# A change to a kernel

A Trainium2 kernel in Tile for eight cores. Each change is traced through the code before it is run; then its result is given, and at the end why.

## The inputs

From the reference program:

~~~python
kernel_name = 'mk_adaln_ffn_d1_seqx_r2_c54201'
_drawn_inputs = setup_float32
def setup_float32(seed: int=0):
    np.random.seed(seed)
    _w = jnp.asarray
    def _rec_inputs():
        import jax
        import jax.numpy as jnp
        _rk = jax.random.key(0)
        x = -0.000125 + 0.9999 * jax.random.normal(jax.random.fold_in(_rk, 1), (8, 512, 1024), jnp.float32)
        _lenS = 512 - jax.random.randint(jax.random.fold_in(_rk, 7), (8,), 0, max(1, 512 // 4) + 1, jnp.int32)
        _lenS2 = 512 - jax.random.randint(jax.random.fold_in(_rk, 8), (8,), 0, max(1, 512 // 4) + 1, jnp.int32)
        cond_2048 = 0.000782532 + 0.100527 * jax.random.normal(jax.random.fold_in(_rk, 11), (8, 1024), jnp.float32)
        return (x, cond_2048)
    x, cond_2048 = _rec_inputs()
    def _L0_cond_setup():
        import jax, jax.numpy as jnp
        import numpy as np
        key = jax.random.key(0)
        k1, k2, k3 = jax.random.split(key, 3)
        B, L, D, K = (4, 2048, 1024, 4)
        x = jax.random.normal(k1, (B, L, D), dtype=jnp.float32)
        w = jax.random.normal(k2, (K, 1, D), dtype=jnp.float32) * 0.1
        b = jax.random.normal(k3, (D,), dtype=jnp.float32) * 0.1
        return {'x': x, 'w': w, 'b': b}
    _L0_cond_all = _L0_cond_setup()
    _L0_cond_in = {k: v for k, v in _L0_cond_all.items() if k in ('b',)}
    del _L0_cond_all
    def _L0_ffn_setup():
        import jax, jax.numpy as jnp
        import numpy as np
        B, S, H, E = (2, 2048, 1024, 8)
        key = jax.random.key(0)
        k1, k2, k3 = jax.random.split(key, 3)
        x = jax.random.normal(k1, (B, S, H), dtype=jnp.float32)
        w_router = jax.random.normal(k2, (E, H), dtype=jnp.float32) * (1.0 / np.sqrt(H))
        w_experts = jax.random.normal(k3, (E, H, H), dtype=jnp.float32) * (1.0 / np.sqrt(H))
        return {'x': x, 'w_router': w_router, 'w_experts': w_experts}
    _L0_ffn_all = _L0_ffn_setup()
    _L0_ffn_in = {k: v for k, v in _L0_ffn_all.items() if k in ('w_router', 'w_experts')}
    del _L0_ffn_all
    return {'x': x, 'cond_2048': cond_2048, 'L0_cond_b': _L0_cond_in['b'], 'L0_ffn_w_router': _L0_ffn_in['w_router'], 'L0_ffn_w_experts': _L0_ffn_in['w_experts']}
def setup_float32(seed=0):
    import zlib
    import numpy as np
    out = dict(_drawn_inputs(seed))
    spreads = {}
    factors = {}
    for name, (base, spread) in spreads.items():
        noise = np.random.default_rng([zlib.crc32(name.encode()), seed]).standard_normal(out[name].shape)
        drawn = base * np.exp(spread * noise) if base else spread * noise
        out[name] = jnp.asarray(drawn.astype(out[name].dtype))
    for name, factor in factors.items():
        out[name] = (out[name] * factor).astype(out[name].dtype)
    return out
def setup_inputs():
    return {k: jnp.asarray(v).astype(jnp.bfloat16) for k, v in setup_float32(0).items()}
~~~

## The kernel

This version passes the check below.

~~~python
from concourse import mybir
import concourse.bass as bass
import numpy as np
import ml_dtypes
from concourse.libnrt import PhysicalAddress, logical_to_physical_core_id
from concourse.kernels.custom_comms.operand import get_peer_info
bf = mybir.dt.bfloat16
f32 = mybir.dt.float32
i32 = mybir.dt.int32
ALU = mybir.AluOpType
AX = mybir.AxisListType
ALL = [list(range(8))]
NQ, S = 2, 3
ROW = 1026
def input_shard_spec():
    return {}
def _pa(logical):
    return PhysicalAddress.from_phys(logical_to_physical_core_id(logical, 0, trn_type="TRN2"))
def _peer(a, b):
    i = get_peer_info(a, b)
    return i.peer_pid, i.peer_routing_id, i.peer_dma_mask
def kernel(tc, ins, outs):
    nc = tc.nc
    x = ins["x"][:].flatten_outer_dims()
    w = ins["cond_2048"][:]
    b = ins["L0_cond_b"][:]
    wr = ins["L0_ffn_w_router"][:]
    W = ins["L0_ffn_w_experts"][:].flatten_outer_dims()
    out = outs[0][:].flatten_outer_dims()
    V, A, T, G = nc.vector, nc.scalar, nc.tensor, nc.gpsimd
    bfc = np.zeros((128, 640), dtype=ml_dtypes.bfloat16)
    bfc[:, 0:128] = np.eye(128)
    bfc[:, 128:256] = 1.0
    bfc[:, 256:384] = np.triu(np.ones((128, 128)), 1) - 1.0
    bfc[:, 384:512] = np.arange(128)[None, :]
    bfc[:, 512:576] = np.tile(np.eye(64), (2, 1))
    for j in range(2):
        o = 576 + 16 * j
        for pr in range(4):
            bfc[2 * pr + 1 - j, o + pr] = 1.0
        for e in range(8):
            bfc[8 + e, o + 4 + e] = 1.0
        if j == 0:
            bfc[16, o + 12] = 1.0
    bfc_d = nc.inline_tensor(bfc)
    fc = np.zeros((128, 336), dtype=np.float32)
    fc[:, 0:8] = 8 - np.arange(8)
    fc[:, 8:16] = 1.0
    fc[:, 16:24] = 0.0
    fc[:, 24:32] = np.arange(8)
    fc[:, 32:40] = 128.0 * S
    fc[:, 32] = 128.0 * (S - 1)
    fc[:, 40:48] = 128.0
    fc[:, 40] = 0.0
    fc[:, 48:48 + S] = 128.0 * np.arange(S)
    fc[:, 48] = -1.0
    fc[:, 52:52 + S] = 128.0 * (np.arange(S) - 1)
    fc[:, 56] = np.arange(128) + 1
    fc[:, 57:65] = np.arange(8)
    fc[:, 65] = 7 * S
    fc[:, 66:73] = np.arange(7) * S + 2
    for r in range(8):
        for q in range(NQ):
            for ch in range(2):
                o = 80 + 32 * ch + 2 * (r * NQ + q)
                fc[:, o] = 128.0 * (r * 4 + ch * NQ + q)
                fc[:, o + 1] = 128.0 * (r * NQ + q)
    fc[:, 144:272] = 1.0
    fc[:, 144:272:16] = 0.0
    fc[:, 272:304] = 1.0
    fc_d = nc.inline_tensor(fc)
    pc = np.zeros((8, 16), dtype=np.float32)
    pc[:, 0:8] = np.eye(8)
    pc[:, 8:8 + S] = (8 - np.arange(8))[:, None] * 8192.0 + 128.0 * np.arange(S)[None, :]
    pc_d = nc.inline_tensor(pc)
    pid = nc.partition_id()
    pidg = G.partition_id()
    ET = mybir.EngineType
    from contextlib import ExitStack
    def some(gen, n):
        for _ in range(n):
            if next(gen, "end") == "end":
                return
            yield
    def run(*gens):
        gens = list(gens)
        while gens:
            for g in list(gens):
                if next(g, "end") == "end":
                    gens.remove(g)
    with ExitStack() as es:
        pool = es.enter_context(tc.sbuf_pool(name="sb", bufs=1))
        rot = es.enter_context(tc.sbuf_pool(name="rot", bufs=2))
        rg = es.enter_context(tc.sbuf_pool(name="rg", bufs=3))
        pp = es.enter_context(tc.psum_pool(name="ps", bufs=4))
        pt = es.enter_context(tc.psum_pool(name="pt", bufs=2))
        pl = es.enter_context(tc.psum_pool(name="pl", bufs=1))
        fes = es.enter_context(ExitStack())
        front = fes.enter_context(tc.sbuf_pool(name="front", bufs=1))
        es.enter_context(tc.manual_schedule(engines={ET.PE, ET.Activation, ET.DVE, ET.Pool, ET.SP}))
        E = [pool.tile([128, 8, NQ], f32, name="E%d" % ch) for ch in range(2)]
        y_all = [nc.dram_tensor("y_all%d" % ch, [8, NQ, 128, 1024], bf) for ch in range(2)]
        recv = [pool.tile([128, 7 * S + 1, 1024], bf, name="recv0"), pool.tile([128, 7 * S + 1, 1024], bf, name="recv1")]
        recvi = pool.tile([128, 2, 7 * S + 1], i32, name="recvi")
        resi = [pool.tile([128, S], i32, name="resi%d" % ch) for ch in range(2)]
        res = [pool.tile([128, S, 1024], bf, name="res%d" % ch) for ch in range(2)]
        ces = es.enter_context(ExitStack())
        cc = ces.enter_context(tc.collective(replica_groups=ALL, shared_outs=[E[0][:], E[1][:], y_all[0][:], y_all[1][:], recv[0][:], recv[1][:], recvi[:]], sems=16))
        WT = pool.tile([128, 2, 8, 1024], bf, name="WT")
        Wn = [pool.tile([128, 8, 1024], bf, name="Wn%d" % i) for i in range(2)]
        wb = Wn[1][0:17, 0, :]
        cb = pool.tile([128, 640], bf, name="cb")
        nc.scalar.dma_start(out=wb[0:8, :], in_=w)
        nc.sync.dma_start(out=cb[:], in_=bfc_d[:])
        G.dma_start(out=wb[16:17, :], in_=b.unsqueeze(0))
        nc.scalar.dma_start(out=wb[8:16, :], in_=wr)
        ident, ones, ltri, iota, id64 = cb[:, 0:128], cb[:, 128:256], cb[:, 256:384], cb[:, 384:512], cb[:, 512:576]
        flat = recv[1][:].rearrange("p s f -> p (s f)")
        xs = [[WT[:, 1, 2 * a + j, :] for j in range(2)] for a in range(4)]
        x2 = flat[:, 0:8288].rearrange("p (h c) -> p h c", c=518)
        G.memset(x2[:, :, 0:6], 0.0)
        warm = front.tile([128, 128], bf, name="warm")
        V.memset(warm[:], 0.0)
        V.memset(xs[0][1][0:1, :], 0.0)
        for a in range(4):
            nc.sync.dma_start(out=xs[a][0][:], in_=x[bass.ds(pid * 512 + a * 128, 128), :])
            if a == 0:
                nc.sync.dma_start(out=xs[a][1][1:128, :], in_=x[bass.ds(pid * 512, 127), :])
            else:
                nc.sync.dma_start(out=xs[a][1][:], in_=x[bass.ds(pid * 512 + a * 128 - 1, 128), :])
        act0 = front.tile([128, 1], bf, name="act0")
        A.copy(act0[:], warm[:, 0:1])
        cf = pool.tile([128, 336], f32, name="cf")
        nc.scalar.dma_start(out=cf[:], in_=fc_d[:])
        desc, caps, wmask, sid, sid0, pcol = cf[:, 0:8], cf[:, 32:40], cf[:, 40:48], cf[:, 48:48 + S], cf[:, 52:52 + S], cf[:, 56:57]
        nidx, lsrc, smask, sones = cf[:, 57:65], cf[:, 65:73], cf[:, 144:272], cf[:, 272:304]
        cp = pool.tile([128, 16], f32, name="cp")
        nc.scalar.dma_start(out=cp[:], in_=pc_d[bass.ds(pid, 1), :].to_broadcast([128, 16]))
        bb = Wn[1][:, 7, :]
        nc.scalar.dma_start(out=bb, in_=b.partition_broadcast(128))
        def load_w(eng, k, row, h):
            eng.dma_start(out=Wn[k][:, h, :], in_=W[bass.ds(row * 1024 + h * 128, 128), :])
        for h in range(5):
            load_w(nc.sync, 0, pid, h)
        wm = pt.tile([128, 8, 128], bf, name="tp")
        for i in range(32):
            T.transpose(wm[:, 0, :], warm[:], warm[:])
        pw = pl.tile([128, 16, 16], f32, name="pm")
        for hg in range(16):
            for j in range(2):
                T.matmul(pw[64 * j:64 * j + 64, hg, 0:13], lhsT=wb[:, hg * 64:(hg + 1) * 64], rhs=cb[0:17, 576 + 16 * j:576 + 16 * j + 13],
                         start=True, stop=True)
        for i in range(12):
            T.transpose(wm[:, 0, :], warm[:], warm[:])
        w2f = front.tile([128, 16, 13], f32, name="w2f")
        V.tensor_copy(w2f[:], pw[:, :, 0:13])
        w2b = front.tile([128, 16, 13], bf, name="w2b")
        V.tensor_copy(w2b[:], pw[:, :, 0:13])
        D = Wn[1][:, 2:7, :].rearrange("p a f -> p (a f)").rearrange("p (h k c) -> p h k c", k=4, c=80)
        Vf = Wn[1][:, 1, :].bitcast(f32).rearrange("p (h k e) -> p h k e", k=4, e=8)
        G.tensor_tensor(Vf, w2f[:, :, 0:4].unsqueeze(3).to_broadcast([128, 16, 4, 8]),
                        w2f[:, :, 4:12].unsqueeze(2).to_broadcast([128, 16, 4, 8]), op=ALU.mult)
        G.tensor_copy(D[:, :, :, 64:72], Vf)
        G.tensor_tensor(D[:, :, :, 72:80], Vf, D[:, :, :, 64:72], op=ALU.subtract)
        for q in range(4):
            (G if q == 3 else V).tensor_tensor(D[:, 4 * q:4 * q + 4, :, 0:64], id64.unsqueeze(1).unsqueeze(1).to_broadcast([128, 4, 4, 64]),
                                               w2b[:, 4 * q:4 * q + 4, 0:4].unsqueeze(3).to_broadcast([128, 4, 4, 64]), op=ALU.mult)
        def put_x(a):
            for g in range(2):
                px = pt.tile([128, 8, 128], bf, name="tp")
                for h in range(8):
                    for j in range(2):
                        hg = g * 8 + h
                        T.transpose(px[64 * j:64 * j + 64, h, :], xs[a][j][:, hg * 64:(hg + 1) * 64], ident)
                A.copy(x2[:, g * 8:g * 8 + 8, 6 + a * 128:6 + (a + 1) * 128], px[:])
        def keep_warm(px, n):
            for i in range(n):
                T.transpose(px[:, 0, :], ident, ident)
        def put_wt(k, buf, fks, dve=False):
            for fk in fks:
                px = (pp if dve and fk % 2 else pt).tile([128, 8, 128], bf, name="mm" if dve and fk % 2 else "tp")
                for hk in range(8):
                    T.transpose(px[:, hk, :], Wn[k][:, fk, hk * 128:(hk + 1) * 128], ident)
                dst = WT[:, buf, :, fk * 128:(fk + 1) * 128]
                if dve and fk % 2:
                    V.tensor_copy(dst, px[:])
                else:
                    A.copy(dst, px[:])
        cst = pool.tile([128, 8], f32, name="cst")
        def const_logits():
            pc_ = pl.tile([128, 8], f32, name="pm")
            for hg in range(16):
                T.matmul(pc_[:], lhsT=w2b[:, hg, 12:13].to_broadcast([128, 128]), rhs=w2b[:, hg, 4:12], start=(hg == 0), stop=(hg == 15))
            V.tensor_copy(cst[:], pc_[:])
        ls_, ets, parts = {}, {}, [pool.tile([128, NQ, 3, 16], f32, name="parts%d" % ch) for ch in range(2)]
        def top(ch):
            ls = pool.tile([128, NQ, 8], f32, name="ls%d" % ch)
            ls_[ch] = ls
            V.tensor_reduce(ls[:], parts[ch][:].rearrange("p q k (l e) -> p q e (k l)", l=2), axis=AX.X, op=ALU.add)
            yield
            V.tensor_tensor(ls[:], ls[:], cst[:].unsqueeze(1).to_broadcast([128, NQ, 8]), op=ALU.add)
            yield
            mx = pool.tile([128, NQ], f32, name="mx%d" % ch)
            V.tensor_reduce(mx[:], ls[:], axis=AX.X, op=ALU.max)
            yield
            eq = pool.tile([128, NQ, 8], f32, name="eq%d" % ch)
            V.tensor_tensor(eq[:], ls[:], mx[:].unsqueeze(2).to_broadcast([128, NQ, 8]), op=ALU.is_equal)
            yield
            V.tensor_tensor(eq[:], eq[:], desc.unsqueeze(1).to_broadcast([128, NQ, 8]), op=ALU.mult)
            yield
            et = pool.tile([128, NQ], f32, name="et%d" % ch)
            V.tensor_reduce(et[:], eq[:], axis=AX.X, op=ALU.max)
            ets[ch] = et
            yield
        def send_e(ch):
            cc.remote_dma_broadcast_einops(E[ch][:], ets[ch][:], remote_sem=cc.sems[ch], repeat="R p f -> S p R f")
            cc.wait_inc(cc.sems[ch], 16, acquire=[E[ch][:]])
        def conv(a):
            py = [pp.tile([128, 512], f32, name="mm") for i in range(2)]
            pe = pl.tile([128, 4, 80], f32, name="lg")
            for hg in range(16):
                o = pe[:, hg - 12, :] if hg >= 12 else py[hg // 6][:, (hg % 6) * 80:(hg % 6) * 80 + 80]
                for pr in range(4):
                    T.matmul(o, lhsT=x2[:, hg, a * 128 + 2 * pr:a * 128 + 2 * pr + 128], rhs=D[:, hg, pr, :], start=(pr == 0), stop=(pr == 3))
            return [t[:, 0:480].rearrange("p (g c) -> p g c", c=80) for t in py], pe
        def partial(a, pv):
            py, pe = pv
            t = parts[a // NQ]
            for i in range(2):
                V.tensor_reduce(t[:, a % NQ, i, :], py[i][:, :, 64:80].rearrange("p g k -> p k g"), axis=AX.X, op=ALU.add)
            V.tensor_reduce(t[:, a % NQ, 2, :], pe[:, :, 64:80].rearrange("p g k -> p k g"), axis=AX.X, op=ALU.add)
        def ytile(a):
            return xs[a][1] if a < 2 else res[1][:, a - 2, :]
        def conv_e1(a, pv):
            V.tensor_tensor(ytile(a)[:, 768:1024].rearrange("p (g c) -> p g c", c=64), pv[1][:, :, 0:64], bb[:, 768:1024].rearrange("p (g c) -> p g c", c=64), op=ALU.add)
        def conv_e2(a, pv):
            for i in range(2):
                o = slice(i * 384, (i + 1) * 384)
                V.tensor_tensor(ytile(a)[:, o].rearrange("p (g c) -> p g c", c=64), pv[0][i][:, :, 0:64],
                                bb[:, o].rearrange("p (g c) -> p g c", c=64), op=ALU.add)
        def conv_e(a, pv):
            conv_e2(a, pv)
            conv_e1(a, pv)
        def send_y(a, c0=0, c1=1024):
            y = ytile(a)
            cc.remote_dma_broadcast_einops(y_all[a // NQ][:, a % NQ, :, c0:c1], y[:, c0:c1], remote_sem=cc.sems[2 + a], repeat="R p f -> S R p f")
        def wait_y(a, n=1):
            cc.wait_inc(cc.sems[2 + a], 16 * n, acquire=[y_all[a // NQ][:, a % NQ]])
        J = 8 * NQ
        held = pool.tile([128, 1], f32, name="held")
        V.memset(held[:], -1.0)
        class Meta:
            def __init__(self, ch):
                self.ch, self.c = ch, 0
                self.regs, self.b, self.n = {}, {}, {}
                self.OHR = pool.tile([128, J, 128], bf, name="OHR")
            def sm(self, n, dt=f32):
                self.c += 1
                return pool.tile([128] + (n if isinstance(n, list) else [n]), dt, name="m%d_%d" % (self.ch, self.c))
            def onehot(self):
                sm = self.sm
                self.Ej = E[self.ch][:].rearrange("p r a -> p (r a)")
                self.OH = OH = sm([8, J], bf)
                V.tensor_tensor(OH[:], self.Ej.unsqueeze(1).to_broadcast([128, 8, J]), desc.unsqueeze(2).to_broadcast([128, 8, J]), op=ALU.is_equal)
            def counts(self):
                sm = self.sm
                OHf = self.OH[:].rearrange("p e j -> p (e j)")
                self.pm = pm = pl.tile([128, 2, 8 * J], f32, name="pm")
                T.matmul(pm[:, 0], lhsT=ones, rhs=OHf, start=True, stop=True)
                T.matmul(pm[:, 1], lhsT=ltri, rhs=OHf, start=True, stop=True)
                self.inc = sm([8, J])
            def scan(self):
                pm = self.pm
                V.tensor_tensor_scan(self.inc[:].rearrange("p e j -> p (e j)"), smask, pm[:, 0], 0.0, op0=ALU.mult, op1=ALU.add)
            def ranks(self):
                sm, OH = self.sm, self.OH
                rk = sm([8, J])
                rkf = rk[:].rearrange("p e j -> p (e j)")
                V.tensor_tensor(rkf, self.inc[:].rearrange("p e j -> p (e j)"), self.pm[:, 1], op=ALU.add)
                yield
                V.tensor_tensor(rkf, rkf, OH[:].rearrange("p e j -> p (e j)"), op=ALU.mult)
                yield
                rkt = sm(J, i32)
                V.tensor_reduce(rkt[:], rk[:].rearrange("p e j -> p j e"), axis=AX.X, op=ALU.max)
                yield
                ri, ki = sm(J, i32), sm(J, i32)
                V.tensor_scalar(out=ri[:], in0=rkt[:], scalar1=127, scalar2=None, op0=ALU.bitwise_and)
                V.tensor_scalar(out=ki[:], in0=rkt[:], scalar1=-128, scalar2=None, op0=ALU.bitwise_and)
                yield
                rb = sm(J, bf)
                V.tensor_copy(rb[:], ri[:])
                Kt = sm(J)
                V.scalar_tensor_tensor(Kt[:], in0=self.Ej, scalar=8192.0, in1=ki[:], op0=ALU.mult, op1=ALU.add)
                self.Kt = Kt
                yield
                OHR = self.OHR
                h = J // 2
                V.tensor_tensor(OHR[:, 0:h], rb[:, 0:h].unsqueeze(2).to_broadcast([128, h, 128]), iota.unsqueeze(1).to_broadcast([128, h, 128]), op=ALU.is_equal)
                self.match(0, 1, cp[:, 8:9])
                yield
                V.tensor_tensor(OHR[:, h:J], rb[:, h:J].unsqueeze(2).to_broadcast([128, h, 128]), iota.unsqueeze(1).to_broadcast([128, h, 128]), op=ALU.is_equal)
                yield
                self.invert(0, 1)
                yield
            def match(self, s0, s1, key):
                n = s1 - s0
                sm = self.sm
                Mt = sm([J, n])
                V.tensor_tensor(Mt[:], self.Kt[:].unsqueeze(2).to_broadcast([128, J, n]), key.unsqueeze(1).to_broadcast([128, J, n]), op=ALU.is_equal)
                R = sm([J, 2, n], bf)
                P = sm([J, n], bf)
                V.tensor_scalar(out=P[:], in0=Mt[:], scalar1=pcol, scalar2=None, op0=ALU.mult)
                o = 80 + 32 * self.ch
                V.tensor_tensor(R[:], Mt[:].unsqueeze(2).to_broadcast([128, J, 2, n]), cf[:, o:o + 2 * J].rearrange("p (j k) -> p j k", k=2).unsqueeze(3).to_broadcast([128, J, 2, n]), op=ALU.mult)
                self.RP = (R, P)
            def invert(self, s0, s1):
                n = s1 - s0
                R, P = self.RP
                inv = pl.tile([128, 2, n], f32, name="pm")
                invf = inv[:].rearrange("p k s -> p (k s)")
                for j in range(J):
                    T.matmul(invf, lhsT=self.OHR[:, j, :], rhs=R[:, j].rearrange("p k s -> p (k s)"), start=(j == 0), stop=False)
                    T.matmul(inv[:], lhsT=self.OHR[:, j, :], rhs=P[:, j].unsqueeze(1).to_broadcast([128, 2, n]), start=False, stop=(j == J - 1))
                gi = self.sm([2, n], i32)
                V.tensor_scalar(out=gi[:], in0=inv[:], scalar1=-1.0, scalar2=0.0, op0=ALU.add, op1=ALU.max)
                si = self.sm(n, i32)
                em = self.sm(n)
                V.tensor_scalar(out=em[:], in0=inv[:, 0], scalar1=0.0, scalar2=8192.0, op0=ALU.is_equal, op1=ALU.mult)
                V.scalar_tensor_tensor(si[:], in0=inv[:, 0], scalar=-1.0, in1=em[:], op0=ALU.add, op1=ALU.add)
                for s in range(s0, s1):
                    V.tensor_copy(resi[self.ch][:, s:s + 1], si[:, s - s0:s - s0 + 1])
                    self.gi[s] = gi[:, :, s - s0:s - s0 + 1]
            gi, si = None, None
            def slots(self):
                sm = self.sm
                self.gi = {}
                m = sm(8, i32)
                V.tensor_scalar(out=m[:], in0=self.inc[:, :, J - 1], scalar1=127.0, scalar2=None, op0=ALU.add)
                yield
                Tn = sm(8, i32)
                V.tensor_scalar(out=Tn[:], in0=m[:], scalar1=-128, scalar2=None, op0=ALU.bitwise_and)
                yield
                fx = sm([S + 1, 8])
                own = fx[:, S, :]
                V.tensor_tensor(own, Tn[:], caps, op=ALU.min)
                yield
                ov = sm(8)
                V.tensor_tensor(ov[:], Tn[:], own, op=ALU.subtract)
                fs = sm([S, 8])
                V.tensor_tensor(fs[:], sid.unsqueeze(2).to_broadcast([128, S, 8]), own.unsqueeze(1).to_broadcast([128, S, 8]), op=ALU.is_ge)
                yield
                oo = sm([2, 8])
                V.tensor_tensor_scan(oo[:, 1], sones[:, 0:8], ov[:], 0.0, op0=ALU.mult, op1=ALU.add)
                fw = sm([S, 8])
                V.tensor_tensor(fw[:], fs[:], wmask.unsqueeze(1).to_broadcast([128, S, 8]), op=ALU.mult)
                yield
                V.tensor_tensor(oo[:, 0], oo[:, 1], ov[:], op=ALU.subtract)
                fi = sm([S, 8])
                V.tensor_tensor_scan(fi[:].rearrange("p s d -> p (s d)"), sones[:, 0:8 * S], fw[:].rearrange("p s d -> p (s d)"), 0.0, op0=ALU.mult, op1=ALU.add)
                yield
                v3 = sm([3, 8])
                V.tensor_copy(v3[:], cf[:, 8:32].rearrange("p (k e) -> p k e", k=3))
                V.tensor_tensor(fx[:, 0:S, :], fi[:], fw[:], op=ALU.subtract)
                V.scalar_tensor_tensor(v3[:, 1], in0=desc, scalar=8192.0, in1=oo[:, 0], op0=ALU.mult, op1=ALU.subtract)
                yield
                V.tensor_scalar(out=fx[:, S - 1, :], in0=fx[:, S - 1, :], scalar1=fi[:, S - 2, 7:8], scalar2=None, op0=ALU.subtract)
                V.tensor_scalar(out=fx[:, S - 2, :], in0=fi[:, S - 2, :], scalar1=-1.0, scalar2=fi[:, S - 1, 7:8], op0=ALU.mult, op1=ALU.add)
                yield
                V.tensor_scalar(out=fx[:, 0:S, 0], in0=sid0, scalar1=fi[:, S - 1, 7:8], scalar2=None, op0=ALU.add)
                V.tensor_tensor(v3[:, 1], v3[:, 1], caps, op=ALU.add)
                yield
                self.fs, self.fx, self.ovt = fs, fx, oo[:, 1, 7:8]
                fm = sm([S + 1, 8])
                V.tensor_tensor(fm[:], fx[:], cp[:, 0:8].unsqueeze(1).to_broadcast([128, S + 1, 8]), op=ALU.mult)
                yield
                g = sm(S + 1)
                V.tensor_reduce(g[:], fm[:], axis=AX.X, op=ALU.add)
                yield
                fr = sm(S)
                V.tensor_scalar(out=fr[:], in0=sid, scalar1=g[:, S:S + 1], scalar2=None, op0=ALU.is_ge)
                M2 = sm([S, 2, 8])
                V.tensor_tensor(M2[:], g[:, 0:S].unsqueeze(2).unsqueeze(3).to_broadcast([128, S, 2, 8]), oo[:].unsqueeze(1).to_broadcast([128, S, 2, 8]), op=ALU.is_ge)
                yield
                M = sm([S, 8])
                V.tensor_tensor(M[:], M2[:, :, 0], M2[:, :, 1], op=ALU.subtract)
                ok = sm(S)
                V.tensor_tensor(ok[:], fr[:], cp[:, 8:8 + S], op=ALU.mult)
                yield
                V.tensor_tensor(M[:], M[:], fr[:].unsqueeze(2).to_broadcast([128, S, 8]), op=ALU.mult)
                V.tensor_tensor(ok[:], cp[:, 8:8 + S], ok[:], op=ALU.subtract)
                yield
                Q = sm([3, S, 8])
                V.tensor_tensor(Q[:], M[:].unsqueeze(1).to_broadcast([128, 3, S, 8]), v3[:].unsqueeze(2).to_broadcast([128, 3, S, 8]), op=ALU.mult)
                yield
                tri = sm([3, S])
                V.tensor_reduce(tri[:], Q[:], axis=AX.X, op=ALU.add)
                yield
                key = sm(S)
                V.tensor_tensor(key[:], g[:, 0:S], tri[:, 0], op=ALU.mult)
                V.tensor_tensor(ok[:], ok[:], tri[:, 1], op=ALU.add)
                yield
                V.tensor_tensor(key[:], key[:], ok[:], op=ALU.add)
                self.key, self.tri = key, tri
                yield
            def rows(self):
                self.match(1, S, self.key[:, 1:S])
                yield
                self.invert(1, S)
                yield
            def weights(self, s):
                sm, tri = self.sm, self.tri
                regs = self.regs[s] = sm(3, i32)
                v, xe = tri[:, 0, s:s + 1], tri[:, 2, s:s + 1]
                ne = sm(1)
                V.tensor_tensor(ne[:], held[:], xe, op=ALU.not_equal)
                d = sm(1)
                V.tensor_tensor(d[:], xe, held[:], op=ALU.subtract)
                V.tensor_copy(regs[:, 0:1], v)
                V.tensor_copy(regs[:, 2:3], xe)
                yield
                V.tensor_tensor(regs[:, 1:2], ne[:], v, op=ALU.mult)
                V.scalar_tensor_tensor(held[:], in0=d[:], scalar=v, in1=held[:], op0=ALU.mult, op1=ALU.add)
                yield
            def listing(self):
                sm = self.sm
                f = sm(8)
                p8 = sm(8)
                V.tensor_copy(f[:], self.fs[:, S - 1, :])
                V.tensor_copy(p8[:], self.fx[:, S - 1, :])
                yield
                V.tensor_copy(f[:, 0:1], self.fs[:, S - 2, 0:1])
                V.tensor_copy(p8[:, 0:1], self.fx[:, S - 2, 0:1])
                yield
                v = sm(8)
                V.tensor_scalar(out=v[:], in0=p8[:], scalar1=self.ovt, scalar2=None, op0=ALU.is_ge)
                yield
                V.tensor_tensor(v[:], v[:], f[:], op=ALU.mult)
                yield
                V.tensor_scalar(out=v[:], in0=v[:], scalar1=-1.0, scalar2=1.0, op0=ALU.mult, op1=ALU.add)
                yield
                c = sm(8)
                V.tensor_tensor_scan(c[:], sones[:, 0:8], v[:], 0.0, op0=ALU.mult, op1=ALU.add)
                vs = sm(8)
                V.tensor_tensor(vs[:], v[:], lsrc, op=ALU.mult)
                yield
                q = sm([8, 8])
                V.tensor_tensor(p8[:], c[:], v[:], op=ALU.subtract)
                yield
                V.tensor_tensor(q[:], nidx.unsqueeze(2).to_broadcast([128, 8, 8]), p8[:].unsqueeze(1).to_broadcast([128, 8, 8]), op=ALU.is_equal)
                yield
                V.tensor_tensor(q[:], q[:], vs[:].unsqueeze(1).to_broadcast([128, 8, 8]), op=ALU.mult)
                yield
                l8 = sm(8)
                V.tensor_reduce(l8[:], q[:], axis=AX.X, op=ALU.add)
                yield
                li = sm(9, i32)
                V.tensor_copy(li[:, 0:8], l8[:])
                V.tensor_tensor(li[:, 8:9], c[:, 7:8], cp[:, 0:1], op=ALU.mult)
                self.li = li
                yield
            def wn(self, s):
                return 0 if self.ch == 0 and s == 2 else 1
            def load_regs(self, s):
                r, en = self.regs[s], [ET.PE, ET.Activation] + [ET.DVE] * (s > 1)
                self.b[s] = nc.values_load(r[0:1, 0:1], engines=en, min_val=0, max_val=1)
                self.n[s] = nc.values_load(r[0:1, 1:2], engines=en, min_val=0, max_val=1)
        XG = [pool.tile([128, 1024], bf, name="xg%d" % i) for i in range(3)]
        YG = [pool.tile([128, 1024], bf, name="yg%d" % i) for i in range(3)]
        hold = [[0, 1, 2], [0, 1, 0]]
        def gather_x(m, ss):
            for s in ss:
                t = XG[hold[m.ch][s]]
                G.indirect_dma_start(out=t[:], out_offset=None, in_=x, in_offset=bass.IndirectOffsetOnAxis(ap=m.gi[s][:, 0], axis=0))
                m.xg[s] = t
        def gather_y(m, ss):
            for s in ss:
                t = YG[hold[m.ch][s]]
                G.indirect_dma_start(out=t[:], out_offset=None, in_=y_all[m.ch][:].rearrange("r q p f -> (r q p) f"),
                                     in_offset=bass.IndirectOffsetOnAxis(ap=m.gi[s][:, 1], axis=0))
                m.yg[s] = t
        def fetch(m, s):
            e = nc.values_load(m.regs[s][0:1, 2:3], engines=[ET.SP], min_val=0, max_val=7)
            n = nc.values_load(m.regs[s][0:1, 1:2], engines=[ET.SP], min_val=0, max_val=1)
            with tc.If(n == 1):
                for h in range(8):
                    load_w(nc.sync, m.wn(s), e, h)
        def foreign(m, s):
            m.load_regs(s)
            with tc.If(m.n[s] == 1):
                put_wt(m.wn(s), 1, range(8), s > 1)
        def slot_t(m, s, n=0):
            px = pt.tile([128, 8, 128], bf, name="tp")
            keep_warm(px, n)
            for hk in range(8):
                T.transpose(px[:, hk, :], m.yg[s][:, hk * 128:(hk + 1) * 128], ident)
            m.yT[s] = rot.tile([128, 8, 128], bf, name="yT")
            A.copy(m.yT[s][:], px[:])
        def slot_m(m, s, warm=0):
            pm = [pp.tile([128, 512], f32, name="mm") for f in range(2)]
            fs = [slice(f * 512, (f + 1) * 512) for f in range(2)]
            for i in range(warm):
                T.matmul(pm[0][:], lhsT=ident, rhs=m.xg[s][:, fs[0]], start=True, stop=True)
            for f in range(2):
                T.matmul(pm[f][:], lhsT=ident, rhs=m.xg[s][:, fs[f]], start=True, stop=False)
            rs = res[m.ch][:, s, :]
            for f in range(2):
                for hk in range(8):
                    wt = WT[:, bass.ds(m.b[s], 1), hk, fs[f]].rearrange("p a d -> p (a d)") if s else WT[:, 0, hk, fs[f]]
                    T.matmul(pm[f][:], lhsT=m.yT[s][:, hk, :], rhs=wt, start=False, stop=(hk == 7))
                A.copy(rs[:, fs[f]], pm[f][:])
        def send(cc, items, first=False, also=None, own=(), others=None, before=None, parts_=1, final=None):
            for arm in tc.SwitchCoreId([ET.Pool], n=128):
                r = arm.logical % 8
                base = arm.logical - r
                dst = _pa(base)
                if r == 0:
                    if first:
                        cc.wait_entry_barrier(synchronizes=[])
                    if also:
                        also()
                    for ch, s in own:
                        scatter(ch, s, [8])
                    if before:
                        before()
                    for ch, s, *sem in items:
                        n = 0
                        for g in range(len(sem)):
                            rs = [range(1, 8)] if len(sem) == 1 else [range(1, 4), range(4, 8)]
                            tot = sum(bin(_peer(_pa(base + q), dst)[2]).count("1") for q in rs[g])
                            k0, k1 = (rs[g][0] - 1) * S, rs[g][-1] * S
                            acq = [recv[ch][:, k0 + s:k1:S, :]]
                            if s == 0:
                                acq.append(recvi[:, ch, k0:k1])
                            cc.wait_inc(sem[g], tot * (parts_ + (s == 0)), acquire=acq)
                            if s < 2:
                                scatter(ch, s, rs[g])
                    if final:
                        final()
                    continue
                pnc, rid, mask = _peer(arm.pa, dst)
                for ch, s, *sem in items:
                    sem = sem[r > 3] if len(sem) > 1 else sem[0]
                    if s == 0:
                        cc.remote_dma(recvi[:, ch, (r - 1) * S:r * S], resi[ch][:], remote_sem=sem, pid=pnc, routing_id=rid, dma_engine_mask=mask)
                    n = parts_
                    for c in range(n):
                        cs = slice(c * 1024 // n, (c + 1) * 1024 // n)
                        cc.remote_dma(recv[ch][:, (r - 1) * S + s, cs], res[ch][:, s, cs], remote_sem=sem, pid=pnc, routing_id=rid, dma_engine_mask=mask)
                if also:
                    also()
                if others:
                    others()
        def put(src, idx):
            ii = G.indirect_dma_start(out=out, out_offset=bass.IndirectOffsetOnAxis(ap=idx, axis=0), in_=src, in_offset=None,
                                      bounds_check=4095, oob_is_err=False)
            tc.add_to_no_dep_group("sc", ii.ins)
            tc.declare_no_dep(ii.ins, group="sc", reason="disjoint rows")
        def scatter(ch, s, rs):
            for r in rs:
                k = (r - 1) * S + s
                if r < 8:
                    put(recv[ch][:, k, :], recvi[:, ch, k:k + 1])
                else:
                    put(res[ch][:, s, :], resi[ch][:, s:s + 1])
        mark = nc.dram_tensor("mark", [1, 8], f32)
        def after(t):
            nc.sync.dma_start(out=mark[:], in_=t)
        def keep(m):
            V.tensor_copy(recv[m.ch][:, 7 * S, :], res[m.ch][:, 1, :])
            V.tensor_copy(recvi[:, m.ch, 7 * S:7 * S + 1], resi[m.ch][:, 1:2])
        def scatter_list(m):
            lidx = pool.tile([128, 8], i32, name="lidx%d" % m.ch)
            cnt = nc.values_load(m.li[0:1, 8:9], engines=[ET.Pool, ET.DVE], min_val=0, max_val=8)
            def go(n):
                if n == 8:
                    return
                with tc.If(cnt > n):
                    k = nc.values_load(m.li[0:1, n:n + 1], engines=[ET.DVE], min_val=0, max_val=7 * S)
                    st = rg.tile([128, 1024], bf, name="st", bufs=4)
                    V.tensor_copy(st[:], recv[m.ch][:, bass.ds(k, 1), :].rearrange("p a f -> p (a f)"))
                    V.tensor_copy(lidx[:, n:n + 1], recvi[:, m.ch, bass.ds(k, 1)])
                    put(st[:], lidx[:, n:n + 1])
                    go(n + 1)
            go(0)
        with ces:
            put_x(0)
            const_logits()
            put_x(1)
            p0 = conv(0)
            conv_e2(0, p0)
            send_y(0, 0, 640)
            partial(0, p0)
            conv_e1(0, p0)
            p1 = conv(1)
            partial(1, p1)
            run(top(0))
            send_e(0)
            send_y(0, 640, 1024)
            conv_e(1, p1)
            send_y(1)
            for i in range(2):
                after(ytile(1)[0:1, 0:16].bitcast(f32))
            for h in range(5, 8):
                load_w(nc.sync, 0, pid, h)
            mA, mB = Meta(0), Meta(1)
            for m in (mA, mB):
                m.xg, m.yg, m.yT, m.pm_ = {}, {}, {}, {}
            put_x(2)
            put_x(3)
            mA.onehot()
            mA.counts()
            mA.scan()
            put_wt(0, 0, [0])
            p2 = conv(2)
            put_wt(0, 0, [1, 2])
            sA, sB = mA.slots(), mB.slots()
            rA = mA.ranks()
            run(some(rA, 8), some(sA, 10))
            run(rA)
            put_wt(0, 0, [3, 4])
            partial(2, p2)
            conv_e1(2, p2)
            p3 = conv(3)
            put_wt(0, 0, [5, 6, 7])
            conv_e2(2, p2)
            run(some(sA, 4))
            partial(3, p3)
            run(top(1), sA)
            gather_x(mA, [0])
            wait_y(0, 2)
            wait_y(1)
            gather_y(mA, [0])
            for t in (XG[2], YG[2]):
                G.memset(t[:], 0.0)
            slot_t(mA, 0)
            rw = mA.rows()
            next(rw)
            send_e(1)
            send_y(2)
            mB.onehot()
            run(rw)
            gather_x(mA, [1])
            gather_y(mA, [1])
            mB.counts()
            mB.scan()
            run(mA.weights(1))
            slot_m(mA, 0, 1)
            after(res[0][0:1, 0, 0:16].bitcast(f32))
            fetch(mA, 1)
            foreign(mA, 1)
            rB = mB.ranks()
            run(some(rB, 6), some(sB, 5))
            conv_e(3, p3)
            px = pt.tile([128, 8, 128], bf, name="tp")
            keep_warm(px, 14)
            run(rB, some(sB, 3))
            slot_t(mA, 1)
            px = pt.tile([128, 8, 128], bf, name="tp")
            keep_warm(px, 10)
            send(cc, [(0, 0, cc.sems[6], cc.sems[12])], True, lambda: send_y(3), [(0, 0)], lambda: gather_x(mB, [0]), lambda: gather_x(mB, [0]), 2)
            slot_m(mA, 1)
            run(sB)
            run(mB.rows())
            run(mB.weights(1))
            run(mA.weights(2))
            run(mB.weights(2))
            def more(s2):
                wait_y(2)
                wait_y(3)
                gather_y(mB, [0])
                gather_x(mB, [1])
                gather_y(mB, [1])
                if s2:
                    gather_x(mA, [2])
                    gather_y(mA, [2])
            send(cc, [(0, 1, cc.sems[7], cc.sems[13])], parts_=2, others=lambda: more(True), final=lambda: more(False))
            after(mB.yg[0][0:1, 0:16].bitcast(f32))
            fetch(mB, 1)
            fetch(mA, 2)
            for i in range(3):
                px = pt.tile([128, 8, 128], bf, name="tp")
                keep_warm(px, 16)
            slot_t(mB, 0)
            slot_m(mB, 0, 2)
            send(cc, [(1, 0, cc.sems[9], cc.sems[14])], others=lambda: (gather_x(mB, [2]), gather_y(mB, [2])), parts_=2)
            slot_t(mB, 1)
            foreign(mB, 1)
            slot_m(mB, 1)
            fetch(mB, 2)
            foreign(mA, 2)
            slot_t(mA, 2)
            keep(mA)
            keep(mB)
            run(mA.listing(), mB.listing())
            slot_m(mA, 2)
            send(cc, [(1, 1, cc.sems[10], cc.sems[15])], own=[(1, 0)], parts_=2)
            foreign(mB, 2)
            slot_t(mB, 2)
            slot_m(mB, 2)
            send(cc, [(0, 2, cc.sems[8]), (1, 2, cc.sems[11])])
        scatter_list(mA)
        scatter_list(mB)
~~~

## The check

Each version is built for the chip and then run in the instruction-level simulator with its race detector on. The run must end, and the outputs must be finite and agree with the reference within bounds. A version can fail by a data race, a semaphore race, a deadlock, NaN or inf, wrong values, a read of memory that it has not written, or a refusal by the build. The simulator fills memory that was never written with NaN and refuses most reads of bytes that still belong to an earlier tile. Tile gives a tile its slot at its first write; tiles of one tag take their slots in the order in which the code first writes them, while other ready work may be reordered; a deadlock over slots is found when the kernel is built.

## Change 1, to the kernel above

~~~diff
--- before.py
+++ after.py
@@ -484,8 +484,9 @@
             with tc.If(n == 1):
                 for h in range(8):
                     load_w(nc.sync, m.wn(s), e, h)
-        def foreign(m, s):
-            m.load_regs(s)
+        def foreign(m, s, load=True):
+            if load:
+                m.load_regs(s)
             with tc.If(m.n[s] == 1):
                 put_wt(m.wn(s), 1, range(8), s > 1)
         def slot_t(m, s, n=0):
@@ -645,44 +646,36 @@
             mB.scan()
             run(mA.weights(1))
             slot_m(mA, 0, 1)
-            after(res[0][0:1, 0, 0:16].bitcast(f32))
-            fetch(mA, 1)
-            foreign(mA, 1)
+            mA.load_regs(1)
             rB = mB.ranks()
             run(some(rB, 6), some(sB, 5))
             conv_e(3, p3)
-            px = pt.tile([128, 8, 128], bf, name="tp")
-            keep_warm(px, 14)
             run(rB, some(sB, 3))
             slot_t(mA, 1)
-            px = pt.tile([128, 8, 128], bf, name="tp")
-            keep_warm(px, 10)
-            send(cc, [(0, 0, cc.sems[6], cc.sems[12])], True, lambda: send_y(3), [(0, 0)], lambda: gather_x(mB, [0]), lambda: gather_x(mB, [0]), 2)
-            slot_m(mA, 1)
-            run(sB)
-            run(mB.rows())
-            run(mB.weights(1))
-            run(mA.weights(2))
-            run(mB.weights(2))
-            def more(s2):
+            after(res[0][0:1, 0, 0:16].bitcast(f32))
+            fetch(mA, 1)
+            def early():
+                gather_x(mB, [0])
                 wait_y(2)
                 wait_y(3)
                 gather_y(mB, [0])
-                gather_x(mB, [1])
-                gather_y(mB, [1])
-                if s2:
-                    gather_x(mA, [2])
-                    gather_y(mA, [2])
-            send(cc, [(0, 1, cc.sems[7], cc.sems[13])], parts_=2, others=lambda: more(True), final=lambda: more(False))
-            after(mB.yg[0][0:1, 0:16].bitcast(f32))
+            send(cc, [(0, 0, cc.sems[6], cc.sems[12])], True, lambda: send_y(3), [(0, 0)], early, lambda: gather_x(mB, [0]), 2, final=lambda: (wait_y(2), wait_y(3), gather_y(mB, [0])))
+            foreign(mA, 1, False)
+            slot_m(mA, 1)
+            sent = pool.tile([1, 16], f32, name="sent")
+            send(cc, [(0, 1, cc.sems[7], cc.sems[13])], parts_=2, others=lambda: G.memset(sent[:], 0.0), before=lambda: G.memset(sent[:], 0.0))
+            run(sB)
+            run(mB.weights(1))
+            run(mA.weights(2))
+            run(mB.rows(), mB.weights(2))
+            after(sent[:, 0:8])
+            slot_t(mB, 0)
+            gather_x(mB, [1])
+            gather_y(mB, [1])
+            slot_m(mB, 0)
             fetch(mB, 1)
             fetch(mA, 2)
-            for i in range(3):
-                px = pt.tile([128, 8, 128], bf, name="tp")
-                keep_warm(px, 16)
-            slot_t(mB, 0)
-            slot_m(mB, 0, 2)
-            send(cc, [(1, 0, cc.sems[9], cc.sems[14])], others=lambda: (gather_x(mB, [2]), gather_y(mB, [2])), parts_=2)
+            send(cc, [(1, 0, cc.sems[9], cc.sems[14])], parts_=2, others=lambda: (gather_x(mA, [2]), gather_y(mA, [2]), gather_x(mB, [2]), gather_y(mB, [2])))
             slot_t(mB, 1)
             foreign(mB, 1)
             slot_m(mB, 1)
@@ -693,7 +686,7 @@
             keep(mB)
             run(mA.listing(), mB.listing())
             slot_m(mA, 2)
-            send(cc, [(1, 1, cc.sems[10], cc.sems[15])], own=[(1, 0)], parts_=2)
+            send(cc, [(1, 1, cc.sems[10])], own=[(1, 0)])
             foreign(mB, 2)
             slot_t(mB, 2)
             slot_m(mB, 2)
~~~

### Trace

1. The hunks, in order.
 - `foreign` gains `load=True`; `load_regs` becomes optional.
 - `mA.load_regs(1)` stays after `slot_m(mA, 0, 1)`. `after(res[0]...)` and `fetch(mA, 1)` move behind `slot_t(mA, 1)`, and the transposing part of `foreign` moves behind the first send. Two `keep_warm` blocks (tag `tp`) go.
 - The first send waits for y 2 and 3 and gathers YG[0]: through `early` on cores 1-7 and `final` on core 0.
 - New tile `sent` [1,16] f32 is memset in the arms of the second send and read by `after(sent[:, 0:8])`.
 - `run(sB)`, weights and `mB.rows()` move behind the second send; rows interleaves with `mB.weights(2)`.
 - `gather_x/y(mB, [1])` leave the switch. The slot-2 gathers of mA join those of mB in the (1,0) send. More warm-up goes.
 - The (1,1) send uses only `sems[10]`, with one part.

2. Registers of mA slot 1. `run(mA.weights(1))` writes `regs[1]` before `mA.load_regs(1)`. For s=1 the engines are PE and Activation, which are the ones that use `m.n[s]` in `foreign` and `m.b[s]` in `slot_m`. SP loads its own pair inside `fetch`. Does `foreign(mA, 1, False)` find `m.n[1]`? It was set by that call. `foreign(mB, 1)`, `(mA, 2)` and `(mB, 2)` keep the default and load theirs.

3. Wn[1] and `bb`. `bb = Wn[1][:, 7, :]`, and `fetch(mA, 1)` may overwrite all eight planes of Wn[1]. `conv_e(3, p3)` reads `bb` and now stands before the fetch, so the last reader of the bias precedes the overwrite. D sits in planes 2-6 and was last read by `conv(3)`, earlier still. The fetch precedes `foreign(mA, 1, False)` in the code, and its `put_wt` reads Wn[1] after it. The new order is safer for the bias than the old.

4. PSUM. Tag `mm` has 4 banks, `tp` 2, `pm` and `lg` 1 each: 8 in all. Between `conv(3)` and `conv_e(3)`, p3 holds two `mm` tiles and `lg`. `slot_m(mA, 0)` takes the other two and copies them out. `foreign` with s=1 passes `dve=False`, so it uses only `tp`, and it now runs after p3 is freed. `pm` goes counts, ranks' invert, then rows' invert for mB, each read before the next. The removed keep-warm tiles carried no result. No bank cycle appears.

5. The first send's arguments are `first=True`, `also=send_y(3)`, `own=[(0,0)]`, `others=early`, `before=gather_x`, `parts_=2`, and `final` by keyword. Core 0 runs the entry wait, `send_y(3)`, its own scatter, `gather_x`, the waits on sems 6 and 12, then `final`. Cores 1-7 run the remote DMAs of slot 0, `send_y(3)`, then `early`. Can they wait on one another for ever? A core of 1-7 waits for core 0's y3, which core 0 sends before its receive waits. Core 0 waits for data that the others issue before any y wait. `send_y(2)` was issued far earlier by all. Nothing closes a cycle.

6. Counts of sems 4 and 5. Each core takes exactly one arm, and each arm holds one `wait_y(2)` and one `wait_y(3)` at 16. The old `more` with the same waits is gone, so neither wait is repeated. The increments come only from one `send_y(2)` and one `send_y(3)` per core. The counts are unchanged.

7. Gather indices of mB slot 0. `self.gi = {}` runs at the first step of `sB`, during `some(sB, 5)`. rB's 6 steps stop before `invert(0, 1)`, which is its last work. `run(rB, some(sB, 3))` then fills `gi[0]` and `resi[1][:, 0]` before the send. YG[0] was last read by `slot_t(mA, 0)` and XG[0] by `slot_m(mA, 0)`, both earlier in code and tracked on local tiles.

8. Does `gather_y(mB, [1])`, now outside the switch, read y_all[1] unordered against remote writes? It issues on Pool, and every Pool arm has already passed both waits, with `acquire=[y_all[1][:, 0]]` and `[:, 1]`. The DMA is issued after the full count, which the Trainium skill's DMA page names as the point where data has landed. `gi[1]` comes from `mB.rows()`, which precedes it. `slot_t(mA, 1)` and `slot_m(mA, 1)` have read YG[1] and XG[1] earlier.

9. Slot-2 gathers. On cores 1-7, XG[2]/YG[2] take mA and XG[0]/YG[0] take mB, after `slot_m(mB, 0)`. y_all[0] was waited for with counts 32 and 16. Core 0 gathers neither. Its XG[2]/YG[2] hold the memset zeros and XG[0]/YG[0] the slot-0 rows, so `slot_t` reads initialised bytes; no send or scatter uses core 0's slot 2, since `own` lists only slot 0 and keep copies slot 1. `m.xg[2]` is set while tracing the other arms.

10. `sent`. Is it written on every path? Core 0 calls `before()` and cores 1-7 call `others()`; both memset all 16 values. A Pool memset into SBUF is legal. The first write lies in an arm while the reader lies behind the switch, so the slot must outlive the arm; the tile comes from the outer `pool`, under a tag of its own, so nothing else claims it. Shapes: `mark` [1,8] f32 against `sent[:, 0:8]` [1,8] f32. On core 0 the memset precedes its receive waits, so SP is not held behind them.

11. Space in bytes per partition, rounding small tiles to 32.
 - Large: recv 90112, res 12288, WT 32768, Wn 32768, XG/YG 12288, OHR 4096 (one tag), yT 4096, st 8192: 196608.
 - cb, cf, cp, cst, E, recvi, resi, parts, top's tiles, held, lidx: 4352.
 - Two Metas at about 4512: 9024. Front: 1536.
 - Sum 211520; with `sent` at 64, 211584. The limit is about 208 KiB, so about 1,200 remain.

12. Weights order. `held` is changed by mA1, mB1, mA2, mB2, and the buffer-1 uses follow the same order. `run(sB)` sets `tri` and `key` before weights and rows. Interleaving rows with `weights(2)` mixes instructions on disjoint tiles: rows touches Kt, key, OHR, resi and gi; weights touches held, tri and regs. `tri` is only read.

13. Does a remote write into recv[1] strike core 0's x2, which covers its first 8288 elements? The first such data write is the (1,0) send. Each sender has passed `wait_y(3)` in the first send; core 0's y3 follows `conv(3)` through the DVE adds, so the last x2 read is finished. The order that the old `more` supplied is now supplied earlier.

14. Overwriting res[1]. `slot_m(mB, 0)` writes slot 0, the source of `send_y(2)`; `slot_m(mB, 1)` writes slot 1, the source of `send_y(3)`. Both come after those sends in code, and after Pool's y waits through YG[0] and YG[1]. `res[0][:, 1]` is written only once before its send.

15. The (1,1) send. With one semaphore, `rs = [range(1, 8)]`, k0=0, k1=21, and the acquire is `recv[1][:, 1:21:3, :]`, seven slots. `tot` sums the seven masks, times `(1 + 0)`. Each sender takes `sem[0]` and sends one part of 1024 columns, so the increments equal the wait. Sem 15 has neither a wait nor an increment. `own=[(1,0)]` scatters core 0's slot 0 once.

16. The second send on core 0 waits for (0,1), for which the others need `slot_m(mA, 1)`. The gathers of mB slot 1 behind it are delayed, but no peer waits for core 0 there.

17. No fault was found. The riskiest new access is the out-of-switch read of y_all[1], closed by `wait_y(2), wait_y(3)` in both `early` and `final`. Next is `sent`, first written in an arm, closed by the memset in both roles. The residual doubt is how the builder carries that slot across the arms. The forecast is a pass.

Verdict before the run: it passes the check (chance of passing: 86 in 100).

### Result

The version passed the check.

## Why change 1 passed

A near version read memory that it had not written, or went out of bounds:

~~~text
concourse.bass_interp.WorkerFailure: Worker process crashed during simulation: 1 (exit code 1)
Worker 1 raised RuntimeError: Attempt to read data for sbuf tensor sent_3241 (id: 111) accessed memory that's uninitialized
~~~

From that version to this one:

~~~diff
--- before.py
+++ after.py
@@ -664,7 +664,9 @@
             slot_m(mA, 1)
             sent = pool.tile([1, 16], f32, name="sent")
-            send(cc, [(0, 1, cc.sems[7], cc.sems[13])], parts_=2, others=lambda: G.memset(sent[:], 0.0))
+            send(cc, [(0, 1, cc.sems[7], cc.sems[13])], parts_=2, others=lambda: G.memset(sent[:], 0.0), before=lambda: G.memset(sent[:], 0.0))
             run(sB)
-            run(mA.weights(2), mB.rows())
+            run(mB.weights(1))
+            run(mA.weights(2))
+            run(mB.rows(), mB.weights(2))
             after(sent[:, 0:8])
             slot_t(mB, 0)
@@ -672,6 +674,4 @@
             gather_y(mB, [1])
             slot_m(mB, 0)
-            run(mB.weights(1))
-            run(mB.weights(2))
             fetch(mB, 1)
             fetch(mA, 2)
~~~

The place where this version could most easily have broken is `sent`. It is first written inside the arms of the second `send`, and `after(sent[:, 0:8])` reads it behind the join on every core. In `send`, the r == 0 arm ends in `continue` before the line `if others: others()`. A memset given only as `others=` therefore runs on the other seven roles and never on r == 0.

The near version passed exactly that, and its run stopped with "sbuf tensor sent_3241" reading memory "that's uninitialized". The message names the tile; that the failing worker ran the r == 0 arm is likely, since no other role lacks the write. This version adds `before=lambda: G.memset(sent[:], 0.0)`, which the r == 0 arm calls, so each core writes all 16 values. The rule that reads need a prior write comes from the check and the message; the missing path comes from the code.

The other moved read, `gather_y(mB, [1])` outside the switch, holds because `early` and `final` both declare `wait_y(2)` and `wait_y(3)` with `acquire=` on the two parts of `y_all[1]`. These declarations hold no engine; a dependent read behind the join waits for the announced count. `mB.weights(1)` before `mA.weights(2)` also keeps `held` in the order in which the experts are used.

On a chip. No chip run of this version is shown, and a pass in the simulator leaves that open.

The trace in hindsight. The forecast was right. Step 10 decided it, by finding a memset in both roles.

Step 8 is loose in "every Pool arm has already passed both waits": `cc.wait_inc` here executes nothing and holds no engine; later reads and writes of the acquired `y_all[1]` wait, and `gather_y(mB, [0])` at the end of each arm is the one that holds Pool.

Step 13 is loose in "Each sender has passed `wait_y(3)`" in the same way: what its Pool has passed is that gather in `early`. The data write is ordered because `res[1][:, 0]` is computed from YG[0], whose gather reads the acquired `y_all[1]`.

Steps 5 and 14 make the same slip where they let core 0 run "the waits on sems 6 and 12" and speak of "Pool's y waits": the scatters that read the acquired `recv` and `recvi`, and the gathers that read `y_all[1]`, are what wait. Their conclusions stand.

The space sum of 211584 against about 208 KiB, with about 1,200 left, recounts correctly. The pass settles in the simulator the doubt about a slot first written in an arm.

To carry over. When a tile is written only through callbacks of a per-core switch and read behind the join, check that every role's path calls a writer, in particular a role that leaves the arm early with `continue`.
